# A change to a kernel

A Trainium2 kernel in raw Bass. Each change is traced through the code before it is run; then its result is given, and at the end why.

## The inputs

From the reference program:

~~~python
kernel_name = 'mk_recurrent_d1_jaxref_r4_9e49bf'
~~~

The reference program's inputs, by name, type and shape:

~~~text
L0_attn_hidden_states: float32 [4, 512, 512]
L0_attn_slope_rate: float32 [16, 1, 1]
L0_attn_w_qkv: float32 [6144, 512]
L0_attn_w_gate: float32 [2048, 512]
L0_attn_w_out: float32 [512, 2048]
L0_attn_norm_w: float32 [2048]
L0_ffn_router_weight: float32 [64, 512]
L0_ffn_router_bias: float32 [64]
L0_ffn_expert_bias: float32 [64, 512]
~~~

## The kernel

This version passes the check below. Parts that the changes do not touch are left out, as marked.

~~~python
from contextlib import ExitStack
import concourse.bass as bass
from concourse import mybir
F32 = mybir.dt.float32
F32R = mybir.dt.float32r
ALU = mybir.AluOpType
ACT = mybir.ActivationFunctionType
AX = mybir.AxisListType
NB = 4
T = 512
H = 512
NH = 16
HD = 128
NE = 64
C = 128
NPAIR = NH // 2
CYC = 2 * NPAIR
SLOTS = 28
# ... lines 19 to 22 left out
NXT = 4
X11, X21, X22, XT1, XT2, XT3, XT4 = range(7)
A11, A12, AS1, AS2, AS3, AS4, A22 = range(7)
PROD = {1: (A11, X11), 2: (A12, X21), 3: (AS4, X22), 4: (A22, XT4), 5: (AS1, XT1), 6: (AS2, XT2), 7: (AS3, XT3)}
GV, GQ0, GG, GQ1 = range(4)
def build(nc, x, wp, nw, slope, rw, rb, eb, out):
    with ExitStack() as ctx:
        def sb(name, shape, dt=F32):
            return ctx.enter_context(nc.sbuf_tensor(name, shape, dt))
        def pb(name):
# ... lines 33 to 38 stand in the diff
        WL = sb("WL", [128, 2, 7 * 256], F32R)
        STG = sb("STG", [128, 3, 1024])
        ST = sb("ST", [128, 1024])
        OH = sb("OH", [128, 1024], F32R)
        OL = sb("OL", [128, 1024], F32R)
        Y = sb("Y", [128, 2, 4, H])
        Q = sb("Q", [128, 2, T])
        K = sb("K", [128, 2, T])
        G = sb("G", [128, 2, 2, T])
        VT = sb("VT", [128, 2, 2, T])
# ... lines 49 to 51 left out
        KV = sb("KV", [128, 3, C])
        SQ = sb("SQ", [128, T])
        GH = sb("GH", [128, 2, 2, T], F32R)
        GL = sb("GL", [128, 2, 2, T], F32R)
        SS = sb("SS", [128, 2, T])
        DQ = sb("DQ", [128, NH, DQW])
        XR = sb("XR", [128, NXT, H])
# ... lines 59 to 63 left out
        WT = sb("WT", [128, 2, T], F32R)
# ... lines 65 to 70 left out
        ident = sb("ident", [128, 128])
        ones = sb("ones", [128, 4])
        half_ = sb("half_", [128, 4])
        ik = sb("ik", [128, 1])
        NW = sb("NW", [128, NH])
# ... lines 76 to 81 left out
        rs = sb("rs", [128, 2, 4, 2])
        nb = sb("nb", [128, 4])
        sv = sb("sv", [128, 4])
        rr = sb("rr", [128, 2, 4])
        BA = pb("BA")
        BS = [pb("BS0"), pb("BS1")]
        BD = pb("BD")
        PS = pb("PS")
        PT = pb("PT")
        PO = pb("PO")
        PX = pb("PX")
        prog = {e: [] for e in ("pe", "act", "dve", "pool", "sp")}
        waited = {e: {} for e in prog}
        done = {e: sem(f"s_{e}") for e in ("pe", "act", "dve", "pool")}
        count = {s.name: 0 for s in done.values()}
        def dsem(name):
            s = sem(name)
# ... lines 99 to 104 stand in the diff
        s_nw = dsem("s_nw")
        s_rw = dsem("s_rw")
        s_rb = dsem("s_rb")
        s_eb = dsem("s_eb")
        s_out = [dsem(f"s_out{i}") for i in range(NXT)]
        def raw(e, f):
            prog[e].append(f)
        def op(e, f):
            s = done[e]
            count[s.name] += 1
            prog[e].append(lambda eng: f(eng).then_inc(s, 1))
            return s, count[s.name]
        def dma(s, f):
            count[s.name] += 16
            prog["sp"].append(lambda eng: f(eng).then_inc(s, 16))
            return s, count[s.name]
        def wait(e, *tokens):
            for t in tokens:
                if t and t[1] > waited[e].get(t[0].name, 0):
                    waited[e][t[0].name] = t[1]
                    prog[e].append(lambda eng, t=t: eng.wait_ge(t[0], t[1]))
        def f32(ap):
            return ap.bitcast(F32)
        def mm3(eng, o, ah, al, bh, bl_, first, last, skip=False):
            eng.matmul(o, ah, bh, start=first, stop=False, skip_group_check=skip)
            eng.matmul(o, ah, bl_, start=False, stop=False, skip_group_check=skip)
            return eng.matmul(o, al, bh, start=False, stop=last, skip_group_check=skip)
        zero = P[:, 1, :]
        ixq = P[:, 0, 0:DQW]
        tk = {}
# ... lines 135 to 140 left out
            def pe(e):
                for b in BS:
                    e.matmul(b[:, :], zero[:, 0:128], zero, start=True, stop=True)
                for _ in range(WARM):
                    i = e.matmul(PX[:, 0:128], zero[:, 0:128], zero[:, 0:128], start=True, stop=True)
                return i
# ... lines 147 to 198 left out
        xr_free = [None] * NXT
        xr_next = [0]
        def x_tile(b, t, *more):
            k = xr_next[0] % NXT
            xr_next[0] += 1
            wait("sp", xr_free[k], *more)
            return XR[:, k, :], dma(s_x[k], lambda e: e.dma_start(XR[:, k, :], x[b, t * 128:(t + 1) * 128, :])), k
        def x_stats(h, t, tiles):
            wait("dve", tk.get("rs"))
            for i, (ap, tok, k) in enumerate(tiles):
                wait("dve", tok)
                a = op("dve", lambda e, i=i, ap=ap: e.bn_stats(st6[:, i, :], ap))
            wait("dve", a)
            for i in range(2):
                a = op("dve", lambda e, i=i: e.bn_aggr(mv[:, h, t, i, :], st6[:, i, :]))
            wait("dve", a)
            a = op("dve", lambda e: e.tensor_scalar(ve[:, :], mv[:, h, t, :, 1], LN_EPS, None, ALU.add))
            wait("pool", a, tk["half"])
            tk["rs"] = tk["rs", h, t] = op("pool", lambda e: e.tensor_tensor(
                rs[:, h, t, :], ve[:, :], half_[:, 0:2], ALU.pow))
# ... lines 219 to 221 left out
        def x_norm(h, t, tiles):
            (a0, tok0, _), (a1, tok1, _) = tiles
            wait("dve", tk["rs", h, t], tok0)
            a = op("dve", lambda e: e.scalar_tensor_tensor(nb[:, t:t + 1], mv[:, h, t, 1, 0:1], -1.0,
                                                           rs[:, h, t, 1:2], ALU.mult, ALU.mult))
            n0 = normed(h, t, 0, a0, a0)
            wait("act", a, tok1, tk["rs", h, t])
            n1 = op("act", lambda e: e.activation(a1, a1, ACT.Identity, bias=nb[:, t:t + 1],
                                                  scale=rs[:, h, t, 1:2]))
            tk["xn", h, t] = (n0, n1)
        def x_turn(h, t, tiles, banks, low="dve"):
            turned = []
            wait("pe", tk["ident"])
            for i, (ap, tok, k) in enumerate(tiles):
                bank, free = banks[i]
                wait("pe", tk["xn", h, t][i], *[f for f in free if f])
                def pe(e, ap=ap, bank=bank):
                    for kt in range(4):
                        s = slice(kt * 128, (kt + 1) * 128)
                        m = e.transpose(bank[:, s], ap[:, s], ident[:, :])
                    return m
# ... lines 243 to 248 left out
            tt = (K[:, :, :] if second else VT[:, 0, :, :]).rearrange("p a (k n) -> p (a k) n", k=4)
            at_ = VT[:, 1, t % 2, :].rearrange("p (k n) -> p k n", k=4)
            wait("act", turned[0], tk.get("x_old"), tk.get(("at", t % 2)), tk.get("vt_old"))
            ca = op("act", lambda e: e.activation(at_, a, ACT.Copy))
            ha = op("act", lambda e: e.activation(XH[:, 0:4, s], a, ACT.Copy))
            wait("dve", turned[1], ca, tk.get(("tt", second)), tk.get("vt_old"))
# ... lines 255 to 260 left out
            t4 = op("dve", lambda e: e.tensor_tensor(tt[:, 6:8, :], a[:, 2:4, :], tt[:, 2:4, :], ALU.subtract))
            t3 = op("dve", lambda e: e.tensor_tensor(tt[:, 4:6, :], tt[:, 2:4, :], at_[:, 0:2, :], ALU.subtract))
            la = op("dve", lambda e: e.tensor_tensor(XL[:, 0:4, s], a, f32(XH[:, 0:4, s]), ALU.subtract))
            wait("dve", hb)
            lb = op("dve", lambda e: e.tensor_tensor(XL[:, 4:6, s], b[:, 2:4, :], f32(XH[:, 4:6, s]), ALU.subtract))
            wait("act", t3)
            ht = op("act", lambda e: e.activation(XH[:, 6:14, s], tt, ACT.Copy))
            wait(low, ht)
            lt = op(low, lambda e: e.tensor_tensor(XL[:, 6:14, s], tt, f32(XH[:, 6:14, s]), ALU.subtract))
            tk["at", t % 2] = t3
# ... lines 271 to 281 stand in the diff
            src = STG[:, n % 3, :]
            a11, a12, a21, a22 = (src[:, i * 256:(i + 1) * 256] for i in range(4))
            s1, s2, s3, s4 = (ST[:, i * 256:(i + 1) * 256] for i in range(4))
            wait("pool", tk["stg", n], tk.get("st_h"), tk.get("st_l"))
            a = op("pool", lambda e: e.tensor_tensor(s1, a21, a22, ALU.add))
            op("pool", lambda e: e.tensor_tensor(s3, a11, a21, ALU.subtract))
            wait("pool", a)
            a = op("pool", lambda e: e.tensor_tensor(s2, s1, a11, ALU.subtract))
# ... lines 290 to 292 left out
        W_PARTS = [(0, 2, "stg", 0, 2), (2, 5, "s3", 0, 3), (5, 6, "s4", 3, 4), (6, 7, "stg", 3, 4)]
        def w_parts(g, which):
# ... lines 295 to 297 left out
            for i in which:
                b0, b1, of, s0, s1 = W_PARTS[i]
                dst = slice(b0 * 256, b1 * 256)
                src = (STG[:, n % 3, :] if of == "stg" else ST)[:, s0 * 256:s1 * 256]
                old = [tk.get(("prod", g - 2, q)) for q, (wb, _) in PROD.items() if b0 <= wb < b1]
                wait("act", tk["stg", n] if of == "stg" else tk[of, g], *old)
                a = op("act", lambda e, dst=dst, src=src: e.activation(WH[:, u, dst], src, ACT.Copy))
                if of != "stg":
                    tk["st_h"] = a
                wait("pool", a)
                a = op("pool", lambda e, dst=dst, src=src: e.tensor_tensor(
                    WL[:, u, dst], src, f32(WH[:, u, dst]), ALU.subtract))
                if of != "stg":
                    tk["st_l"] = a
                for b in range(b0, b1):
                    tk["w", g, b] = a
                if i == 3:
# ... lines 315 to 337 stand in the diff
            u = g % 2
            wb, xb = PROD[q]
            chain = BS[g % 2]
# ... lines 341 to 348 stand in the diff
                wait("pe", *tk.get("bd_free", ()))
            elif q in (6, 2):
                wait("pe", tk["seed", g])
            elif q == 7:
                wait("pe", tk["u2", g])
            elif q == 3:
                wait("pe", tk["c22", g])
            elif q == 4:
                wait("pe", tk["u3", g])
            def pe(e):
                for kt in range(2):
                    w = slice(wb * 256 + kt * 128, wb * 256 + (kt + 1) * 128)
                    i = mm3(e, bank[:, :], WH[:, u, w], WL[:, u, w], XH[:, 2 * xb + kt, :], XL[:, 2 * xb + kt, :],
# ... lines 362 to 367 stand in the diff
            elif q == 6:
                later.append((keep_u2, (g, chain, d)))
            elif q == 2:
                tk["ba_free"] = evict(g, 0, 0, BA, d)
            elif q == 7:
                dst = place(g, 1, 1)
                wait("act", d, *place_free(g, 1, 1))
                tk["u3", g] = a = op("act", lambda e: e.activation(dst, chain[:, :], ACT.Copy))
                wait("dve", a, tk["prod", g, 5])
                tk["c22", g] = op("dve", lambda e: e.tensor_tensor(dst, dst, BD[:, :], ALU.add))
                later.append((evict, (g, 1, 1, None, tk["c22", g])))
            elif q == 3:
                dst = place(g, 0, 1)
                wait("dve", d, tk["u2", g])
                a = op("dve", lambda e: e.tensor_tensor(dst, dst, BD[:, :], ALU.add))
                tk["bd_free"] = (a,)
                evict(g, 0, 1, None, a)
            elif q == 4:
                tk["bs_free", g % 2] = evict(g, 1, 0, chain, d)
        def keep_u2(g, chain, d):
# ... lines 388 to 409 stand in the diff
            wait("act", tok)
            if bank is not None:
                wait("act", *[t for t in place_free(g, o, b) if t])
            a = op("act", lambda e: e.activation(dst, src, func))
            if k == GV:
                tk["vt", c, o, b] = a
            elif k == GG:
# ... lines 417 to 420 left out
        def chunk(k):
            return slice(k * C, (k + 1) * C)
        def v_turn(c, r, b):
            wait("pe", tk["vt", c, r, b], tk["ident"], *tk.get("px", ()))
            def pe(e):
                for t in range(4):
                    m = e.transpose(PX[:, chunk(t)], VT[:, r, b, chunk(t)], ident[:, :])
                return m
            d = op("pe", pe)
            tk["vt_read", r, b] = d
            wait("act", d, tk.get(("v_read", b)))
            a = op("act", lambda e: e.activation(V[:, b, :, :], PX[:, :].rearrange("p (t n) -> p t n", t=4), ACT.Copy))
            tk["v", c, r, b] = a
# ... lines 434 to 446 stand in the diff
                DQ[:, h, 0:C].unsqueeze(1).to_broadcast([128, 4, C]), ALU.mult))
# ... lines 448 to 460 stand in the diff
            h = 2 * (c % NPAIR) + r
            wait("pe", tk["kd"], tk["v", c, r, b])
            def pe(e):
                for i in range(3):
                    m = e.matmul(PT[:, chunk(i)], KD[:, chunk(i)], V[:, b, i, :], start=True, stop=True)
                return m
            tk["state"] = s = op("pe", pe)
            past = DQ[:, h, 2 * C - 1:2 * C]
            wait("dve", s, tk.get("inter"), tk["dq", h // 4])
            a = op("dve", lambda e: e.tensor_copy(KV[:, 0, :], PT[:, chunk(0)]))
            for i in (1, 2):
                wait("dve", a)
                a = op("dve", lambda e, i=i: e.scalar_tensor_tensor(KV[:, i, :], KV[:, i - 1, :], past,
                                                                    PT[:, chunk(i)], ALU.mult, ALU.add))
            tk["kv"] = a
# ... lines 476 to 485 stand in the diff
            tk["q_read", b] = (d,)
            wait("dve", d)
            o = PO[:, C:4 * C].rearrange("p (k m) -> p k m", k=3)
            tk["scaled"] = op("dve", lambda e: e.tensor_tensor(
                o, o, DQ[:, h, C:2 * C].unsqueeze(1).to_broadcast([128, 3, C]), ALU.mult))
        def intra(c, r, b):
            wait("pe", tk["scaled"], tk["p", b], tk["v", c, r, b])
            def pe(e):
                for k in range(4):
                    m = e.matmul(PO[:, chunk(k)], V[:, b, k, :], P[:, b, chunk(k)], start=False, stop=True,
                                 skip_group_check=True)
                return m
# ... lines 498 to 516 stand in the diff
                a = op("pool", lambda e: e.tensor_copy(SS[:, b, :], SQ[:, :]))
            else:
# ... lines 519 to 543 stand in the diff
            wait("dve", a)
# ... lines 545 to 552 stand in the diff
            def pe(e):
                for n, (kt, i) in enumerate(terms):
                    w = RX[:, kt, :, :].rearrange("p k e -> p (k e)")
                    e.matmul(PX[:, :], w, XH[:, i, :], start=(n == 0), stop=False)
                    m = e.matmul(PX[:, :], w, XL[:, i, :], start=False, stop=(n == len(terms) - 1))
                return m
            d = op("pe", pe)
            wait("act", d, tk["rb"], tk.get("lg_read"), tk["router"])
            tk["lg"] = op("act", lambda e: e.activation(LG[:, :], PX[:, :], ACT.Identity, bias=RB[:, 0:1]))
            tk["px"] = (tk["lg"],)
        def ffn_exp(b):
            wait("pe", tk["lg"], *tk.get("px", ()))
            def pe(e):
                for t in range(4):
                    m = e.transpose(PX[:, t * 128:(t + 1) * 128], LG[:, t * 128:(t + 1) * 128], ident[:, :])
                return m
            d = op("pe", pe)
            src = PX[:, :].rearrange("p (t k e) -> p t k e", t=4, k=2)
            wait("dve", d)
            dve_chain(lambda e: e.tensor_copy(SC[:, :, :], src[:, :, 0, :]))
            tk["px"] = (dve_chain(lambda e: e.tensor_tensor(SC[:, :, :], SC[:, :, :], src[:, :, 1, :], ALU.add)),)
# ... lines 574 to 578 left out
        def ffn_scores(b):
# ... lines 580 to 590 left out
        def ffn_weights(b):
            wait("dve", tk["l"], tk.get(("sw_read", b)))
# ... lines 593 to 597 left out
        def ffn_turn(b):
            wait("pe", tk["wx"], *tk.get("px", ()))
            def pe(e):
                for t in range(4):
                    s = slice(t * 128, (t + 1) * 128)
                    m = e.transpose(PX[:, s], LG[:, s], ident[:, :])
                return m
            d = op("pe", pe)
            tk["lg_read"] = d
            wait("act", d, tk.get(("wt_read", b)))
# ... lines 608 to 631 stand in the diff
                e.matmul(PX[:, :], w, EH[:, :], start=True, stop=False)
                return e.matmul(PX[:, :], w, EL[:, :], start=False, stop=True)
            d = op("pe", pe)
            tk["wt_read", b] = d
            wait("dve", d, n)
            a = op("dve", lambda e: e.scalar_tensor_tensor(dst, dst, sw[:, b, t:t + 1], PX[:, :], ALU.mult, ALU.add))
# ... lines 638 to 656 stand in the diff
        def inserts(s):
            for f, a in at.pop(s, ()):
                f(*a)
        later = []
        def flush():
            while later:
                f, a = later.pop(0)
# ... lines 664 to 700 stand in the diff
                    s = SLOTS * c + 7 * k
                    plan(s + 2, w_sums, g + 2)
                    plan(s + 3, w_parts, g + 2, (0,))
# ... lines 704 to 741 stand in the diff
                if t < 2:
                    tile_of[0, t] = [(spots[2 * t + i], dma(s_xs[2 * t + i], lambda e, t=t, i=i: e.dma_start(
                        spots[2 * t + i], x[i, t * 128:(t + 1) * 128, :])), None) for i in range(2)]
                else:
                    load_tiles(0, t)
                if t == 0:
                    tk["sl"] = dma(s_sl, lambda e: e.dma_start(SL[:, :], slope.partition_broadcast(128)))
                if t == 1:
                    w_load(0)
# ... lines 751 to 779 left out
        w_parts(1, (0, 1, 2, 3))
        tk["ba_free"], tk["bd_free"] = first_free[0][0], (first_free[0][1],)
        tk["px"], tk["po"] = (first_free[1][0],), (first_free[1][1],)
        tk["g_read", 0, 0] = tk["g_read", 0, 1] = tk["g_read", 1, 0] = tk["g_read", 1, 1] = tk["xa", 0, 3]
        for g in range(4 * CYC):
# ... lines 785 to 794 stand in the diff
                if i == 4:
                    flush()
# ... lines 797 to 827 stand in the diff
        with nc.Block() as block:
            @block.tensor
            def _(eng):
                for f in prog["pe"]:
                    f(eng)
            @block.scalar
            def _(eng):
# ... lines 835 to 837 left out
            def _(eng):
# ... lines 839 to 841 left out
            def _(eng):
# ... lines 843 to 845 left out
            def _(eng):
                for f in prog["sp"]:
                    f(eng)
def layout(a):
    import numpy as np
    def tiles(w):
        return w.T.reshape(4, 128, w.shape[0]).transpose(1, 0, 2).reshape(128, -1)
    rb = np.asarray(a["L0_ffn_router_bias"])
    qkv, gate, wo = (np.asarray(a[f"L0_attn_w_{n}"]) for n in ("qkv", "gate", "out"))
    heads = qkv.reshape(NH, 3, HD, H)
    wp = np.empty((NPAIR, 5, 128, 1024), qkv.dtype)
    for p in range(NPAIR):
        h0, h1 = 2 * p, 2 * p + 1
        wp[p, 0] = np.concatenate([tiles(heads[h0, 2]), tiles(heads[h1, 2])], 1)
        wp[p, 1] = np.concatenate([tiles(heads[h0, 0]), tiles(heads[h0, 1])], 1)
        wp[p, 2] = np.concatenate([tiles(gate[h * HD:(h + 1) * HD]) for h in (h0, h1)], 1)
        wp[p, 3] = np.concatenate([tiles(heads[h1, 0]), tiles(heads[h1, 1])], 1)
        wp[p, 4] = np.concatenate([wo[:, h * HD:(h + 1) * HD].T for h in (h0, h1)], 1)
# ... lines 864 to 872 left out
def kernel(**inputs):
# ... lines 874 to 878 left out
    for name, a in layout(inputs).items():
        arrays[f"in_{name}"] = a = np.ascontiguousarray(a)
        args.append(nc.dram_tensor(f"in_{name}", a.shape, mybir.dt.from_np(a.dtype), kind="ExternalInput").ap())
# ... lines 882 to 885 left out
~~~

## The check

Each version is built for the chip and then run in the instruction-level simulator with its race detector on. The run must end, and the outputs must be finite and agree with the reference within bounds. A version can fail by a data race, a semaphore race, a deadlock, NaN or inf, wrong values, a read of memory that it has not written, or a refusal by the build. The simulator fills memory that was never written with NaN and refuses most reads of bytes that still belong to an earlier tile.

## Change 1, to the kernel above

~~~diff
--- before.py
+++ after.py
@@ -33,6 +33,9 @@
             return ctx.enter_context(nc.psum_tensor(name, [128, 512], F32))
         def sem(name):
             return ctx.enter_context(nc.semaphore(name))
+        dxh = nc.dram_tensor("dxh", (128, 14, T), F32, kind="Internal").ap()
+        dxl = nc.dram_tensor("dxl", (128, 14, T), F32, kind="Internal").ap()
+        dgd = nc.dram_tensor("dgd", (NB, T, H), F32, kind="Internal").ap()
         XH = sb("XH", [128, 14, T], F32R)
         XL = sb("XL", [128, 14, T], F32R)
         WH = sb("WH", [128, 2, 7 * 256], F32R)
@@ -99,6 +102,13 @@
             count[s.name] = 0
             return s
         s_x = [dsem(f"s_x{i}") for i in range(NXT)]
+        s_xb = [dsem(f"s_xb{i}") for i in range(7)]
+        s_us = dsem("s_us")
+        s_gl = [dsem(f"s_gl{i}") for i in range(NXT)]
+        s_gs = [dsem(f"s_gs{i}") for i in range(NXT)]
+        s_tx = [dsem(f"s_tx{i}") for i in range(8)]
+        s_tg = [dsem(f"s_tg{i}") for i in range(8)]
+        s_to = [dsem(f"s_to{i}") for i in range(8)]
         s_xs = [dsem(f"s_xs{i}") for i in range(4)]
         s_stg = [dsem(f"s_stg{i}") for i in range(3)]
         s_sl = dsem("s_sl")
@@ -271,11 +281,15 @@
             tk["tt", second] = lt
             tk["xa", h, t], tk["xt", h, t] = lb, lt
             return la, lb
+        def kind(g):
+            c, k = divmod(g, 4)
+            return (GV, GQ0, GQ1, GG)[k] if c == CYC - 1 else k
         stg_free = [None, None, None]
         def w_load(n):
             c, k = divmod(n, 5)
             wait("sp", *(stg_free[n % 3] or ()))
-            tk["stg", n] = dma(s_stg[n % 3], lambda e: e.dma_start(STG[:, n % 3, :], wp[c % NPAIR, k]))
+            tk["stg", n] = dma(s_stg[n % 3], lambda e: e.dma_start(
+                STG[:, n % 3, :], wp[c % NPAIR, kind(4 * c + k) if k < 4 else k]))
         def w_sums(g):
             c, k = divmod(g, 4)
             n = 5 * c + k
@@ -315,23 +329,21 @@
                     stg_free[n % 3] = (a,)
                     if n + 3 < 5 * CYC:
                         w_load(n + 3)
-        def o_parts(c):
+        def o_parts(c, r):
             n = 5 * c + 4
-            p = c % NPAIR
+            h = 2 * (c % NPAIR) + r
+            s = slice(r * 512, (r + 1) * 512)
             wait("act", tk["stg", n], tk["nw"], tk.get(("y", c - 1, 0, 3)), tk.get(("y", c - 1, 1, 3)))
             wait("dve", tk["stg", n], tk["nw"])
-            for r in range(2):
-                s = slice(r * 512, (r + 1) * 512)
-                h = 2 * p + r
-                a = op("act", lambda e, s=s, h=h: e.activation(OH[:, s], STG[:, n % 3, s], ACT.Copy,
-                                                               scale=NW[:, h:h + 1]))
-                wait("dve", a)
-                a = op("dve", lambda e, s=s, h=h: e.scalar_tensor_tensor(
-                    OL[:, s], STG[:, n % 3, s], NW[:, h:h + 1], f32(OH[:, s]), ALU.mult, ALU.subtract))
+            a = op("act", lambda e: e.activation(OH[:, s], STG[:, n % 3, s], ACT.Copy, scale=NW[:, h:h + 1]))
+            wait("dve", a)
+            a = op("dve", lambda e: e.scalar_tensor_tensor(
+                OL[:, s], STG[:, n % 3, s], NW[:, h:h + 1], f32(OH[:, s]), ALU.mult, ALU.subtract))
             tk["o", c] = a
-            stg_free[n % 3] = (a,)
-            if n + 3 < 5 * CYC:
-                w_load(n + 3)
+            if r:
+                stg_free[n % 3] = (a,)
+                if n + 3 < 5 * CYC:
+                    w_load(n + 3)
         def product(g, q):
             c, k = divmod(g, 4)
             h = c // NPAIR
@@ -341,8 +353,11 @@
             bank = BA if q in (1, 2) else BD if q in (5, 3) else chain
             first = q in (1, 5)
             wait("pe", tk["w", g, wb])
-            for t in range(4):
-                wait("pe", tk["xa" if xb < 3 else "xt", h, t])
+            if h:
+                wait("pe", tk["xb", xb])
+            else:
+                for t in range(4):
+                    wait("pe", tk["xa" if xb < 3 else "xt", h, t])
             if q == 1:
                 wait("pe", tk.get("ba_free"))
             elif q == 5:
@@ -362,6 +377,8 @@
                             first and kt == 0, q in (2, 3, 4) and kt == 1, True)
                 return i
             tk["prod", g, q] = d = op("pe", pe)
+            if h == 0 and c == NPAIR - 1 and k == 3:
+                x_block(xb, d)
             if q == 1:
                 wait("act", d, tk.get(("bs_free", g % 2)))
                 tk["seed", g] = op("act", lambda e: e.activation(chain[:, :], BA[:, :], ACT.Copy))
@@ -388,22 +405,28 @@
             dst = place(g, 0, 1)
             wait("act", d, *place_free(g, 0, 1))
             tk["u2", g] = op("act", lambda e: e.activation(dst, chain[:, :], ACT.Copy))
+        def q_at(c, r, b):
+            return STG[:, 2, b * T:(b + 1) * T] if c == CYC - 1 and r else Q[:, b, :]
+        def k_at(c, r, b):
+            return ST[:, b * T:(b + 1) * T] if c == CYC - 1 and r else K[:, b, :]
         def place(g, o, b):
-            k = g % 4
+            k = kind(g)
             if k == GV:
                 return VT[:, o, b, :]
             if k == GG:
                 return G[:, o, b, :]
-            return (K if o else Q)[:, b, :]
+            return (k_at if o else q_at)(g // 4, int(k == GQ1), b)
         def place_free(g, o, b):
-            k = g % 4
+            k = kind(g)
             if k == GV:
                 return tk.get(("vt_read", o, b), ()), *tk.get("tt_read", ())
             if k == GG:
                 return (tk.get(("g_read", o, b), ()),)
+            if k == GQ1 and g // 4 == CYC - 1:
+                return (tk["st_h"], tk["st_l"]) if o else stg_free[2]
             return *tk.get(("k_read" if o else "q_read", b), ()), *tk.get("tt_read", ())
         def evict(g, o, b, bank, tok):
-            c, k = divmod(g, 4)
+            c, k = g // 4, kind(g)
             dst = place(g, o, b)
             func = ACT.Sigmoid if k == GG else ACT.Silu
             src = dst if bank is None else bank[:, :]
@@ -434,13 +457,15 @@
             tk["px"] = (a,)
         def scores(c, r, b):
             h = 2 * (c % NPAIR) + r
+            q, kk = q_at(c, r, b), k_at(c, r, b)
             wait("pe", tk["q", c, r, b], tk["k", c, r, b], *tk.get("ps", ()))
             def pe(e):
                 for k in range(4):
-                    m = e.matmul(PS[:, chunk(k)], K[:, b, chunk(k)], Q[:, b, chunk(k)], start=True, stop=True)
+                    m = e.matmul(PS[:, chunk(k)], kk[:, chunk(k)], q[:, chunk(k)], start=True, stop=True)
                 return m
             d = op("pe", pe)
             tk["score", b] = d
+            tk["k_read", b] = (d, tk.get(("turned", b)))
             wait("dve", d, tk["dq", h // 4], tk.get(("p_read", b)), tk["ixq"])
             tk["p", b] = op("dve", lambda e: e.tensor_tensor(
                 P[:, b, :].rearrange("p (k m) -> p k m", k=4), PS[:, :].rearrange("p (k m) -> p k m", k=4),
@@ -448,13 +473,15 @@
             tk["ps"] = (tk["p", b],)
         def k_turn(c, r, b):
             h = 2 * (c % NPAIR) + r
+            kk = k_at(c, r, b)
             wait("pe", tk["k", c, r, b], tk["ident"], *tk.get("pt", ()))
             def pe(e):
                 for i in range(3):
-                    m = e.transpose(PT[:, chunk(i)], K[:, b, chunk(i)], ident[:, :])
+                    m = e.transpose(PT[:, chunk(i)], kk[:, chunk(i)], ident[:, :])
                 return m
             d = op("pe", pe)
-            tk["k_read", b] = (d, tk["score", b])
+            tk["turned", b] = d
+            tk["k_read", b] = (d, tk.get(("score", b)))
             wait("act", d, tk["ke"], tk.get("state"))
             tk["kd"] = op("act", lambda e: e.activation(KD[:, :], PT[:, 0:3 * C], ACT.Copy, scale=KE[:, h:h + 1]))
         def states(c, r, b):
@@ -476,10 +503,11 @@
             tk["pt"] = (a,)
         def inter(c, r, b):
             h = 2 * (c % NPAIR) + r
+            q = q_at(c, r, b)
             wait("pe", tk["kv"], *tk.get("po", ()))
             def pe(e):
                 for k in (1, 2, 3):
-                    m = e.matmul(PO[:, chunk(k)], KV[:, k - 1, :], Q[:, b, chunk(k)], start=(k == 1), stop=False,
+                    m = e.matmul(PO[:, chunk(k)], KV[:, k - 1, :], q[:, chunk(k)], start=(k == 1), stop=False,
                                  skip_group_check=True)
                 return m
             tk["inter"] = d = op("pe", pe)
@@ -498,19 +526,14 @@
             tk["out", c, r, b] = d = op("pe", pe)
             tk["p_read", b] = d
             tk["v_read", b] = d
-        def gate(c, r, b):
-            d = tk["out", c, r, b]
-            wait("dve", d, tk["g", c, r, b])
-            gf = G[:, r, b, :]
-            a = op("dve", lambda e: e.tensor_tensor(gf, PO[:, :], gf, ALU.mult))
-            wait("act", a, tk.get("sq_read"))
+        def save(c, r, b):
+            wait("act", tk["out", c, r, b], tk["vt_read", r, b])
+            tk["kept", r, b] = op("act", lambda e: e.activation(VT[:, r, b, :], PO[:, :], ACT.Copy))
+            squares(c, r, b)
+        def squares(c, r, b):
+            wait("act", tk["out", c, r, b], tk.get("sq_read"))
             q = op("act", lambda e: e.activation(SQ[:, :], PO[:, :], ACT.Square))
             tk["po"] = (q,)
-            wait("dve", a, tk.get(("y", c - 1, b, 3)))
-            a = op("dve", lambda e: e.tensor_copy(GH[:, r, b, :], gf))
-            wait("dve", a)
-            tk["gl", r, b] = tk["g_read", r, b] = op("dve", lambda e: e.tensor_tensor(
-                GL[:, r, b, :], gf, f32(GH[:, r, b, :]), ALU.subtract))
             wait("pool", q)
             if c % NPAIR == 0 and r == 0:
                 wait("pool", tk.get(("rms", b)))
@@ -519,25 +542,41 @@
                 wait("pool", tk["ss", b])
                 a = op("pool", lambda e: e.tensor_tensor(SS[:, b, :], SS[:, b, :], SQ[:, :], ALU.add))
             tk["ss", b] = tk["sq_read"] = a
-        def ypart(c, b, t):
-            wait("pe", tk["gl", 0, b], tk["gl", 1, b], tk["o", c], *tk.get("px", ()))
+        def gate(c, r, b):
+            late = c == CYC - 1
+            gf = G[:, r, b, :]
+            o = VT[:, r, b, :] if late else PO[:, :]
+            wait("dve", tk["kept", r, b] if late else tk["out", c, r, b], tk["g", c, r, b])
+            a = op("dve", lambda e: e.tensor_tensor(gf, o, gf, ALU.mult))
+            wait("act", a)
+            if not late:
+                squares(c, r, b)
+            wait("act", tk.get(("y", c - 1, b, 3)))
+            a = op("act", lambda e: e.activation(GH[:, r, b, :], gf, ACT.Copy))
+            wait("dve", a)
+            tk["gl", r, b] = tk["g_read", r, b] = op("dve", lambda e: e.tensor_tensor(
+                GL[:, r, b, :], gf, f32(GH[:, r, b, :]), ALU.subtract))
+        def ypart(c, b, t, bank=None):
+            bank, free = bank or (PX, tk.get("px", ()))
+            wait("pe", tk["gl", 0, b], tk["gl", 1, b], tk["o", c], *free)
             def pe(e):
                 s = slice(t * 128, (t + 1) * 128)
                 for r in range(2):
                     o = slice(r * 512, (r + 1) * 512)
-                    i = mm3(e, PX[:, :], GH[:, r, b, s], GL[:, r, b, s], OH[:, o], OL[:, o], r == 0, r == 1)
+                    i = mm3(e, bank[:, :], GH[:, r, b, s], GL[:, r, b, s], OH[:, o], OL[:, o], r == 0, r == 1)
                 return i
             tk["y", c, b, t] = d = op("pe", pe)
             dst = Y[:, b, t, :]
             wait("dve", d)
             if c % NPAIR == 0:
                 wait("dve", tk.get(("y_read", b, t)))
-                a = op("dve", lambda e: e.tensor_copy(dst, PX[:, :]))
+                a = op("dve", lambda e: e.tensor_copy(dst, bank[:, :]))
             else:
                 wait("dve", tk["ya", b, t])
-                a = op("dve", lambda e: e.tensor_tensor(dst, dst, PX[:, :], ALU.add))
+                a = op("dve", lambda e: e.tensor_tensor(dst, dst, bank[:, :], ALU.add))
             tk["ya", b, t] = a
-            tk["px"] = (a,)
+            if bank is PX:
+                tk["px"] = (a,)
         L = LG[:, 0:4 * NE].rearrange("p (t e) -> p t e", t=4)
         def dve_chain(f):
             a = op("dve", f)
@@ -545,8 +584,11 @@
             return a
         def ffn_logits(h, b):
             wait("pe", tk["router"], *tk.get("px", ()))
-            for t in range(4):
-                wait("pe", tk["xa", h, t], tk["xt", h, t])
+            if h:
+                wait("pe", *[tk["xb", i] for i in range(7)])
+            else:
+                for t in range(4):
+                    wait("pe", tk["xa", h, t], tk["xt", h, t])
             terms = [(0, 0), (1, 1), (2, 2), (3, 3)] if b == 0 else [(0, 0), (0, 6), (1, 1), (1, 7), (2, 4), (3, 5)]
             if b:
                 terms = [(0, 0), (0, 6), (1, 1), (1, 7), (2, 4), (3, 5)]
@@ -608,24 +650,32 @@
             tk["wt", b] = op("act", lambda e: e.activation(WT[:, b, :], PX[:, :], ACT.Copy))
             tk["px"] = (tk["wt", b],)
         def rms(b):
-            wait("pe", tk["ss", b], *tk.get("px", ()))
+            tk["px"] = (rms_in(b, PX, tk.get("px", ())),)
+        def rms_in(b, bank, free=None):
+            wait("pe", tk["ss", b], *(tk["ps"] if free is None else free))
             def pe(e):
                 for t in range(4):
-                    m = e.matmul(PX[:, t * 4:(t + 1) * 4], SS[:, b, t * 128:(t + 1) * 128], ones[:, :],
+                    m = e.matmul(bank[:, t * 4:(t + 1) * 4], SS[:, b, t * 128:(t + 1) * 128], ones[:, :],
                                  start=True, stop=True)
                 return m
             d = op("pe", pe)
             tk["rms", b] = d
-            src = PX[:, 0:16].rearrange("p (t n) -> p t n", t=4)[:, :, 0]
+            src = bank[:, 0:16].rearrange("p (t n) -> p t n", t=4)[:, :, 0]
             wait("dve", d, tk.get("rr_made"))
             a = op("dve", lambda e: e.tensor_scalar(sv[:, :], src, 1.0 / (NH * HD), RMS_EPS, ALU.mult, ALU.add))
-            tk["px"] = (a,)
+            if free is None:
+                tk["ps"] = (a,)
             wait("pool", a, *[tk.get(("y_read", b, t)) for t in range(4)])
             tk["rr", b] = tk["rr_made"] = op("pool", lambda e: e.tensor_tensor(rr[:, b, :], sv[:, :], half_[:, :], ALU.pow))
-        def g_tile(h, b, t, tile, dst, *free):
-            ap, tok, k = tile
-            wait("dve", tok, *free)
+            return a
+        def g_make(h, b, t):
+            ap, tok, k = x_tile(2 * h + b, t)
+            kg = xr_next[0] % NXT
+            xr_next[0] += 1
+            dst = XR[:, kg, :]
+            wait("dve", tok, xr_free[kg], tk["rs", h, t])
             n = normed(h, t, b, dst, ap)
+            xr_free[k] = n
             wait("pe", tk["wt", b], *tk.get("px", ()))
             w = WT[:, b, t * 128:(t + 1) * 128]
             def pe(e):
@@ -638,19 +688,72 @@
             tk["px"] = (a,)
             tk["sw_read", b] = a
             wait("act", a)
-            return op("act", lambda e: e.activation(dst, dst, ACT.Silu)), n
-        def final(h, b, t, tile, dst, g, en="pool"):
-            ap, tok, k = tile
-            wait("dve", g, tk["rr", b], tk["ya", b, t])
-            a = op("dve", lambda e: e.scalar_tensor_tensor(dst, Y[:, b, t, :], rr[:, b, t:t + 1], dst,
+            a = op("act", lambda e: e.activation(dst, dst, ACT.Silu))
+            wait("sp", a)
+            xr_free[kg] = tk["gd", h, b, t] = dma(s_gs[kg], lambda e: e.dma_start(
+                dgd[2 * h + b, t * 128:(t + 1) * 128, :], dst))
+        def g_load(h, b, t, ap, s, *free):
+            wait("sp", tk["gd", h, b, t], *free)
+            return dma(s, lambda e: e.dma_start(ap, dgd[2 * h + b, t * 128:(t + 1) * 128, :]))
+        def final(h, b, t, xt, gt, s, en="pool"):
+            (xa, xtok), (ga, gtok) = xt, gt
+            wait("dve", gtok, tk["rr", b], tk["ya", b, t])
+            a = op("dve", lambda e: e.scalar_tensor_tensor(ga, Y[:, b, t, :], rr[:, b, t:t + 1], ga,
                                                            ALU.mult, ALU.mult))
             tk["y_read", b, t] = a
-            wait(en, a, tok)
-            a = op(en, lambda e: e.tensor_tensor(ap, ap, dst, ALU.add))
+            wait(en, a, xtok)
+            a = op(en, lambda e: e.tensor_tensor(xa, xa, ga, ALU.add))
             wait("sp", a)
-            o = dma(s_out[k], lambda e: e.dma_start(out[2 * h + b, t * 128:(t + 1) * 128, :], ap))
-            xr_free[k] = o
-            return a
+            return a, dma(s, lambda e: e.dma_start(out[2 * h + b, t * 128:(t + 1) * 128, :], xa))
+        U = XR[:, 2:4, :].rearrange("p a n -> p (a n)")[:, 0:7 * C].rearrange("p (k n) -> p k n", k=7)
+        UH = WT[:, :, :].rearrange("p a n -> p (a n)")[:, 0:7 * C].rearrange("p (k n) -> p k n", k=7)
+        def x_second(t):
+            assert xr_next[0] % NXT == 0
+            load_tiles(1, t)
+            xr_next[0] += 2
+            x_stats(1, t, tile_of[1, t])
+        def x_second_norm(t):
+            x_norm(1, t, tile_of[1, t])
+        def unit_turn(t, kk):
+            tiles = tile_of[1, t]
+            wait("pe", tk["ident"], *tk["xn", 1, t], *tk.get("px", ()))
+            def pe(e):
+                for i, (b, kt) in enumerate(((0, kk), (0, kk + 2), (1, kk + 2), (1, kk))):
+                    m = e.transpose(PX[:, chunk(i)], tiles[b][0][:, chunk(kt)], ident[:, :])
+                return m
+            d = op("pe", pe)
+            if kk:
+                for ap, tok, k in tiles:
+                    xr_free[k] = d
+            wait("act", d, xr_free[2], xr_free[3])
+            tk["ua"] = op("act", lambda e: e.activation(
+                U[:, 0:4, :], PX[:, :].rearrange("p (k n) -> p k n", k=4), ACT.Copy))
+            tk["px"] = (tk["ua"],)
+        def unit_mix(t, kk):
+            def sub(o, x_, y_):
+                return op("dve", lambda e: e.tensor_tensor(U[:, o, :], x_, y_, ALU.subtract))
+            wait("dve", tk["ua"])
+            a = sub(XT1, U[:, XT1, :], U[:, X11, :])
+            wait("dve", a)
+            a = sub(XT2, U[:, X22, :], U[:, XT1, :])
+            wait("dve", a)
+            sub(XT3, U[:, XT2, :], U[:, X11, :])
+            a = sub(XT4, U[:, X21, :], U[:, XT2, :])
+            wait("act", a, tk.get("uh_free"), tk["wt_read", 0], tk["wt_read", 1])
+            tk["uh"] = op("act", lambda e: e.activation(UH, U, ACT.Copy))
+        def unit_low(t, kk):
+            wait("dve", tk["uh"])
+            a = op("dve", lambda e: e.tensor_tensor(U.bitcast(F32R), U, f32(UH), ALU.subtract))
+            s = slice(t * 128, (t + 1) * 128)
+            wait("sp", tk["uh"], a)
+            dma(s_us, lambda e: e.dma_start(dxh[:, kk::2, s], f32(UH)))
+            d = dma(s_us, lambda e: e.dma_start(dxl[:, kk::2, s], U))
+            xr_free[2] = xr_free[3] = tk["uh_free"] = tk["us"] = d
+        def x_block(i, free):
+            s = slice(2 * i, 2 * i + 2)
+            wait("sp", tk["us"], free)
+            dma(s_xb[i], lambda e: e.dma_start(f32(XH[:, s, :]), dxh[:, s, :]))
+            tk["xb", i] = dma(s_xb[i], lambda e: e.dma_start(f32(XL[:, s, :]), dxl[:, s, :]))
         at = {}
         def plan(s, f, *a):
             at.setdefault(s, []).append((f, a))
@@ -664,37 +767,33 @@
                 f(*a)
         def heads_of(c, base):
             for r, s in ((0, base + 7), (1, base + 21)):
-                for b, o in ((0, (7, 7, 9, 11, 13, 14)), (1, (10, 11, 12, 14, 16, 17 if r else 18))):
-                    for f, k in zip((scores, k_turn, states, inter, intra, gate), o):
+                for b, o in ((0, (7, 7, 8, 10, 12, 12)), (1, (11, 10, 12, 14, 16, 16))):
+                    for f, k in zip((k_turn, scores, states, inter, intra, gate), o):
                         plan(s + k, f, c, r, b)
-            for s, r, b in ((12, 0, 0), (16, 0, 1), (25, 1, 0), (27, 1, 1)):
+            for s, r, b in ((11, 0, 0), (13, 0, 1), (25, 1, 0), (27, 1, 1)):
                 plan(base + s, v_turn, c, r, b)
-            for b, ss in ((0, (36, 37, 38, 39)), (1, (41, 43, 50, 52))):
+            for b, ss in ((0, (36, 38, 40, 42)), (1, (44, 46, 48, 50))):
                 for t, s in enumerate(ss):
                     plan(base + s, ypart, c, b, t)
+        def last_heads(c, base):
+            for s, f, r, b in ((11, v_turn, 0, 0), (13, v_turn, 0, 1), (20, v_turn, 1, 0), (24, v_turn, 1, 1),
+                               (14, k_turn, 0, 0), (14, scores, 0, 0), (15, states, 0, 0), (17, inter, 0, 0),
+                               (19, intra, 0, 0), (19, save, 0, 0),
+                               (17, scores, 0, 1), (18, k_turn, 0, 1), (19, states, 0, 1), (21, inter, 0, 1),
+                               (23, intra, 0, 1), (23, save, 0, 1),
+                               (21, k_turn, 1, 0), (21, scores, 1, 0), (22, states, 1, 0), (25, inter, 1, 0),
+                               (26, intra, 1, 0), (26, save, 1, 0),
+                               (24, k_turn, 1, 1), (24, scores, 1, 1), (26, states, 1, 1), (28, inter, 1, 1),
+                               (30, intra, 1, 1), (30, save, 1, 1),
+                               (24, gate, 0, 0), (27, gate, 1, 0), (28, gate, 0, 1), (30, gate, 1, 1)):
+                plan(base + s, f, c, r, b)
         tile_of = {}
         def load_tiles(h, t):
             tile_of[h, t] = [x_tile(2 * h + i, t) for i in range(2)]
-        def half_stats(h, t):
-            load_tiles(h, t)
-            x_stats(h, t, tile_of[h, t])
-            for ap, tok, k in tile_of[h, t]:
-                xr_free[k] = tk["rs", h, t]
-        g_of = {}
-        def g_make(h, b, t):
-            tile, g = x_tile(2 * h + b, t), x_tile_free()
-            g_of[b, t] = (tile, g, *g_tile(h, b, t, tile, g[0], g[1]))
-        def x_tile_free():
-            k = xr_next[0] % NXT
-            xr_next[0] += 1
-            return XR[:, k, :], xr_free[k], k
-        def final_at(h, b, t):
-            tile, g, tok, _ = g_of[b, t]
-            a = final(h, b, t, tile, g[0], tok)
-            xr_free[g[2]] = a
         for c in range(CYC):
             b0 = SLOTS * c
-            plan(b0 + 25, o_parts, c)
+            plan(b0 + 23, o_parts, c, 0)
+            plan(b0 + 26, o_parts, c, 1)
             for k in range(4):
                 g = 4 * c + k
                 if g + 2 < 4 * CYC:
@@ -704,38 +803,45 @@
                     plan(s + 4, w_parts, g + 2, (1,))
                     plan(s + 7, w_parts, g + 2, (2, 3))
         for c in range(CYC):
-            heads_of(c, SLOTS * c)
+            (heads_of if c + 1 < CYC else last_heads)(c, SLOTS * c)
         for h in range(2):
             for b in range(2):
                 base = SLOTS * (NPAIR * h + 1 + b)
-                plan(base + 18, ffn_logits, h, b)
-                plan(base + 20, ffn_exp, b)
-                plan(base + 22, ffn_scores, b)
-                plan(base + 23, ffn_weights, b)
-                plan(base + 26, ffn_turn, b)
+                plan(base + 17, ffn_logits, h, b)
+                plan(base + 19, ffn_exp, b)
+                plan(base + 21, ffn_scores, b)
+                plan(base + 22, ffn_weights, b)
+                plan(base + 23, ffn_turn, b)
+                base = SLOTS * (NPAIR * h + 3 + b)
+                for t, s in enumerate((3, 9, 17, 23)):
+                    plan(base + s, g_make, h, b, t)
         plan(2, router_loads)
         plan(6, router_parts)
         for i, s in enumerate((0, 3, 6, 9)):
             plan(s, decays, i)
+        for t in range(4):
+            base = SLOTS * (5 + t // 2) + 14 * (t % 2)
+            plan(base - 5, x_second, t)
+            plan(base + 1, x_second_norm, t)
+            for kk in range(2):
+                plan(base + 1 + 4 * kk, unit_turn, t, kk)
+                plan(base + 2 + 4 * kk, unit_mix, t, kk)
+                plan(base + 3 + 4 * kk, unit_low, t, kk)
+        fin = {}
+        def final_load(b, t):
+            xt = x_tile(b, t)
+            k = xr_next[0] % NXT
+            xr_next[0] += 1
+            fin[b, t] = (*xt, XR[:, k, :], g_load(0, b, t, XR[:, k, :], s_gl[k], xr_free[k]), k)
+        def final_first(b, t):
+            xa, xtok, k, ga, gtok, kg = fin[b, t]
+            xr_free[kg], xr_free[k] = final(0, b, t, (xa, xtok), (ga, gtok), s_out[k])
         base = SLOTS * NPAIR
-        for t in range(4):
-            plan(base - 60 + 5 * t, half_stats, 1, t)
-        for t in range(2):
-            plan(base - 8 + t, load_tiles, 1, t)
-        plan(base + 12, rms, 0)
-        plan(base + 24, rms, 1)
-        for i, (b, t) in enumerate([(0, 0), (0, 1), (0, 2), (0, 3), (1, 0), (1, 1), (1, 2), (1, 3)]):
-            plan(base + 13 + 2 * i + 5 * (i > 3), g_make, 0, b, t)
-            plan(base + 14 + 2 * i + 5 * (i > 3), final_at, 0, b, t)
-        def turns(h, after):
-            for t in range(4):
-                if (h, t) not in tile_of or t >= 2:
-                    load_tiles(h, t)
-                x_norm(h, t, tile_of[h, t])
-                banks = [(BA, (tk.get("ba_free"),)), (BD, tk.get("bd_free", ()))]
-                la, lb = x_turn(h, t, tile_of[h, t], banks, "dve")
-                tk["ba_free"], tk["bd_free"] = la, (lb,)
-                after(t)
+        plan(base + 13, rms, 0)
+        plan(base + 15, rms, 1)
+        for i, (b, t) in enumerate((b, t) for b in range(2) for t in range(4)):
+            plan(base + 12 + 2 * i, final_load, b, t)
+            plan(base + 15 + 2 * i, final_first, b, t)
         def first_tiles():
             spots = [G[:, i // 2, i % 2, :] for i in range(4)]
             for t in range(4):
@@ -785,10 +891,10 @@
             c, k = divmod(g, 4)
             s = SLOTS * c + 7 * k
             h = c // NPAIR
-            if k == 0 and c % NPAIR == 0:
-                tk["tt_read"] = (tk["tt", 0], tk.get(("tt", 1)))
+            if g == 0:
+                tk["tt_read"] = (tk["tt", 0], tk["tt", 1])
                 product(g, 1)
-            last = (g + 1) % (4 * NPAIR) == 0
+            last = g + 1 == 4 * CYC
             for i, (n, q) in enumerate(((g, 6), (g, 5), (g, 2), (g, 7), (g + 1, 1), (g, 4), (g, 3))):
                 if n == g or not last:
                     product(n, q)
@@ -797,31 +903,44 @@
                 inserts(s + i)
                 if i == 0:
                     flush()
-            if last and g + 1 < 4 * CYC:
-                e0 = s + 7
-                tk["x_old"] = tk["prod", g, 3]
-                tk["vt_old"] = None
-                steps = [range(0, 3), range(3, 5), range(5, 8), range(8, 12)]
-                moved = set()
-                def after(t):
-                    for i in steps[t]:
-                        for f, a in list(at.get(e0 + i, ())):
-                            if a and a[0] == c and f in (scores, k_turn, states, inter, intra, gate, ypart):
-                                at[e0 + i].remove((f, a))
-                                f(*a)
-                turns(1, after)
-        s = SLOTS * CYC
-        for i in range(13):
-            inserts(s + i)
-        rms(0)
-        for i in range(13, 25):
-            inserts(s + i)
-        rms(1)
+        base = SLOTS * (CYC - 1)
+        c = CYC - 1
+        flush()
+        spots = [(XR[:, k, :], (xr_free[k],)) for k in range(NXT)]
+        spots += [(Q[:, i, :], tk["q_read", i]) for i in range(2)]
+        spots += [(K[:, i, :], tk["k_read", i]) for i in range(2)]
+        spots += [(STG[:, u, i * T:(i + 1) * T], stg_free[u]) for u in range(2) for i in range(2)]
+        ends = []
+        tails = {}
+        def tail_load(i, b, t, sx, sg):
+            (xa, xf), (ga, gf) = sx, sg
+            wait("sp", *xf)
+            xt = dma(s_tx[i], lambda e: e.dma_start(xa, x[2 + b, t * 128:(t + 1) * 128, :]))
+            tails[i] = (xa, xt), (ga, g_load(1, b, t, ga, s_tg[i], *gf))
+        order = [(b, t) for b in range(2) for t in range(4)]
+        for i in range(6):
+            tail_load(i, *order[i], spots[2 * i], spots[2 * i + 1])
+        inserts(base + 28)
+        banks = [(PX, tk["px"]), (BA, (tk["ba_free"],)), (BD, tk["bd_free"]), (BS[0], (tk["bs_free", 0],)),
+                 (BS[1], (tk["bs_free", 1],)), (PS, tk["ps"]), (PT, tk["pt"])]
+        for i in range(4):
+            if i == 1:
+                inserts(base + 30)
+            if i == 2:
+                rms_in(0, PS)
+            ypart(c, *order[i], banks[i])
+        for i in range(4):
+            a, o = final(1, *order[i], *tails[i], s_to[i])
+            ends.append(o)
+            if i < 2:
+                tail_load(6 + i, *order[6 + i], (tails[i][0][0], (o,)), (tails[i][1][0], (a,)))
+        rms_in(1, PS)
+        for i in range(4, 8):
+            ypart(c, *order[i], (banks[4], banks[6], banks[1], banks[2])[i - 4] if i < 6 else
+                  ((BA, (tk["ya", 0, 1],)), (BD, (tk["ya", 0, 2],)))[i - 6])
+            ends.append(final(1, *order[i], *tails[i], s_to[i])[1])
         assert not at, at.keys()
-        for b in (0, 1):
-            for t in range(4):
-                g_make(1, b, t)
-                final_at(1, b, t)
+        wait("sp", *ends)
         for i in range(NXT):
             if count[s_out[i].name]:
                 wait("sp", (s_out[i], count[s_out[i].name]))
~~~

### Trace

1. Hunks in order.
 - `dxh`, `dxl`, `dgd`: internal DRAM scratch.
 - 36 new DMA semaphores by the listed families (7+1+4+4+8+8+8 = 40, correcting 36), no new SBUF tensor.
 - `kind(g)`: swaps GG and GQ1 in cycle 15; `w_load` follows it.
 - `o_parts` split by r.
 - `product`: for h=1 waits on `xb`; calls `x_block` at g=31.
 - `q_at`, `k_at`, `place`, `place_free`, `evict`: late head r=1 in STG slot 2 and ST.
 - `scores`, `k_turn`, `inter`: new operands, `k_read` set twice.
 - `save`, `squares`, `gate`: PO copied into VT in cycle 15; GH now written by ACT.
 - `ypart`, `rms_in`: bank choice.
 - `g_make`, `g_load`, `final`: silu tiles pass through `dgd`.
 - `x_second`, `unit_*`, `x_block`: second-half X built in XR[2:4] and WT, stored, reloaded.
 - Slot plans, main loop and tail rewritten.

2. Can the new waits form a cycle? `wait` takes only tokens already returned by `op` or `dma`, in one Python order, so each wait points at an earlier instruction. A missing token would instead be a KeyError, so the slot order matters below.

3. XR rotation. `first_tiles` takes four tiles, so `xr_next` is 4. `g_make` for h=0 runs at slots 87, 93, 101, 107, 115, 121, 129, 135, two tiles each: 20. `x_second(0)` is at 140-5=135 and was planned after `g_make`, so the assert sees 20 % 4 = 0. Each `x_second` adds 4: calls at 135, 149, 163, 177. Tiles 0 and 1 are freed by the second `unit_turn` (145 for t=0), before 149. That closes.

4. U and UH. First `unit_turn` waits ACT on `xr_free[2]` (a normed read) and `xr_free[3]` (a store to `dgd`). UH waits `wt_read` 0 and 1, set by the last `g_make` of each b. The next pair waits for `uh_free`, and U waits for `xr_free[2]`; both are the second s_us token. Two DMAs share s_us, yet the wait is on the sum (32, 64, ...), and the next pair is issued only after `uh`, which waited for the previous sum. The Trainium skill warns about a shared semaphore when a partial count is awaited; here only full sums are.

5. Does ffn_turn(1) overwrite WT while UH is still being stored? It waits only `wt_read` directly. But ffn_logits(1,b) waits on PE for all `xb`, each issued by SP after `tk["us"]`, and ACT waits for PE's transpose. Ordered.

6. Values of U. Transposes give U[0]=x0 tile kk, U[1]=x0 kk+2, U[2]=x1 kk+2, U[3]=x1 kk. XT1 = U3-U0, XT2 = X22-XT1, XT3 = XT2-X11, XT4 = X21-XT2. The printed `t3` and `t4` of `x_turn` agree; the lines for the first two are left out. `kk::2` gives rows 2*block+kk, matching `2 * xb + kt`. DVE read-after-writes each have a wait: before XT2, and before XT3/XT4. `unit_low` waits `uh`, which waited for XT4, and so for XT3 ahead of it. U is written back through `bitcast(F32R)`, so the low part keeps the rounded form. The reload is fp32 on both sides, so HWDGE does not cast. Whether a builder check objects to F32R bytes produced by a DMA is something the Trainium skill does not say.

7. `x_block`. Last `unit_low` is at 182+7=189; blocks load during g=31's products. Product (31,1) comes inside g=30, uses X11 and has c=7,k=3, so block 0 is loaded too. The remaining g=30 products q=4 and q=3 use XT4 and X22, not X11. The seven q of g=31 name seven different blocks, each for the last time. Product (32,1) then waits `tk["xb", 0]`, which exists. Closes.

8. Normal heads. r=0, b=0: K b0 is evicted at slot 12, Q b1 at 13, heads start at 14. Does keep_u2 of GQ1 (slot 21) overwrite Q[1] before inter(0,1) at 7+14=21? `inserts` runs before the i=0 `flush`, so `q_read` is the new one. r=1 meets the same at 35, next cycle's slot 7. KD: k_turn at 14 and 18 with states at 15 and 19; KV: states 19 after inter 17. V[0] is turned at 25, intra at 19; V[1] at 27, intra at 23. `k_read` holds the later PE token in either order.

9. GH on ACT: waits y(c-1,b,3), slots 14 and 22, gates at 19 and 23. GL on DVE waits ACT's copy, so it inherits the PE wait. PO: DVE product, then ACT squares after `wait("act", a)`, so no shared bank access, and `po` covers both. `o_parts` at 23 sees y(c-1,1,3) set at slot 22. `w_load(n+3)` at 26 reaches w_sums at the next cycle's slot 2.

10. Cycle 15. n=77 is in STG slot 2; its parts end at slot 7, and n=80 is never loaded. GQ1 starts at slot 14, keep_u2 waits `stg_free[2]`. ST: w_parts(63,(2,3)) is at slot 14; u3 writes ST at slot 17 and waits the latest `st_h`, `st_l`. Late evictions land at 16, 18, 19, 20; heads r=1 start at 21. G lands at 23, 25, 26, 27; gates at 24, 27, 28, 30. Saves at 19, 23, 26, 30 follow v_turns at 11, 13, 20, 24. V[0] intra 19 then v_turn 20; V[1] intra 23 then 24. P[0] is rewritten at 21 after intra 19, P[1] at 24 after 23. KV: inter 17, 21, 25, 28 interleave with states 15, 19, 22, 26. PO: save 19, inter 21; save 23, inter 25; save 26, inter 28. All close.

11. First-half finals. final_load at 236+2i, final at 239+2i; load i+2 at 240+2i follows it. rms at 237 and 239; squares(8) at 243 waits `rms`. yparts of c=7 are at 232-238 and 240-246, finals at 239-245 and 247-253, c=8 yparts from 260. Y is ordered. `xr_free[kg]` gets the add, `xr_free[k]` the store, as each reader needs.

12. Tail. Twelve spots carry frees for XR, Q, K and STG slots 0 and 1; STG slot 2 and ST, still read by the late head, are not among them. Slots 28 and 30 are the only leftovers, so `assert not at` holds. yparts use PX, BA, BD, BS0, then BS1, PT, BA after ya(0,1), BD after ya(0,2); PS is used only by rms. PT's token follows states at 26. Loads 6 and 7 reuse xa after its output DMA and ga after the add. Each of the 8 tails has its own semaphores, and `ends` is awaited.

13. No fault was found. The riskiest new access is the reload of XH while g=31 reads it and U is still being drained, closed by `wait("sp", tk["us"], free)`. Next is Q[1] in keep_u2, closed by inserts before flush. Residual risk lies in left-out lines and the unseen builder view of DMA-written F32R data. The forecast is a pass.

Verdict before the run: it passes the check (chance of passing: 80 in 100).

### Result

The version passed the check. It also gave the right result on a Trainium2 chip.

## Why change 1 passed

A near version failed with a data race:

~~~text
PsumBankConflict: PSUM bank conflict (core 0): Activation READ(PX) and the earlier PE WRITE(PX) both use PSUM bank 7, partitions 0-31, and nothing orders them: the earlier instruction is PE instruction #1722 and engine Activation is only synchronized with PE instructions through #1710.
Prior Instruction I-2066 :  PE Matmult out=[dt.float32@PX_set:[[512, 128], [1, 512]]] in=[dt.float32r@OH_set+512:[[1024, 128], [1, 512]], dt.float32r@GL_set+1536:[[2048, 128], [1, 128]]] start_tensor_calc=False stop_tensor_calc=True tile_size=(128, 128) tile_position=(0, 0)  update:S[s_pe]++1
[cut]
~~~

From that version to this one:

~~~diff
--- before.py
+++ after.py
@@ -728,11 +728,11 @@
             wait("act", d, xr_free[2], xr_free[3])
             tk["ua"] = op("act", lambda e: e.activation(
-                U[:, 0:3, :], PX[:, 0:3 * C].rearrange("p (k n) -> p k n", k=3), ACT.Copy))
+                U[:, 0:4, :], PX[:, :].rearrange("p (k n) -> p k n", k=4), ACT.Copy))
+            tk["px"] = (tk["ua"],)
         def unit_mix(t, kk):
             def sub(o, x_, y_):
                 return op("dve", lambda e: e.tensor_tensor(U[:, o, :], x_, y_, ALU.subtract))
             wait("dve", tk["ua"])
-            a = sub(XT1, PX[:, chunk(3)], U[:, X11, :])
-            tk["px"] = (a,)
+            a = sub(XT1, U[:, XT1, :], U[:, X11, :])
             wait("dve", a)
             a = sub(XT2, U[:, X22, :], U[:, XT1, :])
~~~

The exposed place is `PX` between `unit_turn` and the next user of that bank. For t=1 and t=3, `unit_turn` with kk=0 runs in slots 155 and 183, and `unit_mix` in 156 and 184. `heads_of` plans its calls first, so in slots 156 and 184 `ypart(c, 1, 0)` (c=4 and 5) is issued before `unit_mix`. Its PE wait is whatever `tk["px"]` holds then.

In this version `unit_turn` itself ends with `tk["px"] = (tk["ua"],)`, so the matmul waits for the ACT copy out of `PX`. DVE no longer reads `PX`; `sub(XT1, U[:, XT1, :], ...)` works in SBUF.

The near version set `px` only in `unit_mix`. A `ypart` issued in between saw the token from before the transposes, and PE wrote `PX` while ACT could still read it. The message fits: PE wrote with `GL_set+1536` (r=1, b=1, t=0) and `OH_set+512`, while ACT was synchronized only through #1710, behind #1722. The message does not say which of the two slots it was. kk=1 has the same gap before slots 160 and 188 (not run separately).

The rule, that two engines may not touch one PSUM bank × quadrant unordered, is in the message and the Trainium skill.

The trace in hindsight. The forecast was right. Steps 3 to 12 recount correctly, and no closing claim is false; step 1's "36 new DMA semaphores" was wrong and corrected in place to 40. Step 2's "A missing token would instead be a KeyError" is too broad: it holds for `tk[...]`, but a missing key read through `tk.get(...)` drops the wait silently, and a key that is set but stale, as `px` was in the near version, raises nothing. The trace's gap is the `px` hand-over: steps 3 to 6 follow XR, `U`, `UH`, WT and `dxh`, but none asks who next writes `PX` after `unit_turn`, though `ypart` is issued before `unit_mix` in slots 156, 160, 184 and 188. Step 13 named the XH reload as riskiest. Step 6 left open whether F32R bytes written by a DMA are accepted; the build and run settle that for this kernel. Step 6 also rested on left-out lines of `x_turn` for XT1 and XT2; the values agreed.

To carry over. When a bank's free token is published by a later planned call than the one that fills the bank, list every user of that bank issued between the two slots, including those earlier in the same slot, and check which token each waits for.
